# A change to a kernel

A Trainium2 kernel in Tile for eight cores. Each change is traced through the code before it is run; then its result is given, and at the end why.

## The inputs

From the reference program:

~~~python
kernel_name = 'mk_conv_preact_d1_conv_nchw384_r2_6287c4'
_drawn_inputs = setup_float32
def setup_float32(seed: int=0):
    np.random.seed(seed)
    _w = jnp.asarray
    def _rec_inputs():
        import jax
        import jax.numpy as jnp
        _gk = jax.random.key(0)
        x = -0.0001538 + 1 * jax.random.normal(jax.random.fold_in(_gk, 1), (16, 192, 32, 32), jnp.float32)
        return x
    x = _rec_inputs()
    def _L0_conv_setup():
        import jax, jax.numpy as jnp
        import numpy as np
        DIM = 192
        DIM_HEAD = 32
        NUM_HEAD = DIM // DIM_HEAD
        SCALE = DIM_HEAD ** (-0.5)
        key = jax.random.key(0)
        k1, k2, k3, k4 = jax.random.split(key, 4)
        x = jax.random.normal(k1, (16, DIM, 32, 32), dtype=jnp.float32)
        qkv_w = jax.random.normal(k2, (3 * DIM, DIM), dtype=jnp.float32) * DIM ** (-0.5)
        proj_w = jax.random.normal(k3, (DIM, DIM), dtype=jnp.float32) * DIM ** (-0.5)
        proj_b = jax.random.normal(k4, (DIM,), dtype=jnp.float32) * 0.01
        return {'x': x, 'qkv_w': qkv_w, 'proj_w': proj_w, 'proj_b': proj_b}
    _L0_conv_all = _L0_conv_setup()
    _L0_conv_in = {k: v for k, v in _L0_conv_all.items() if k in ('qkv_w', 'proj_w', 'proj_b')}
    del _L0_conv_all
    return {'x': x, 'L0_conv_qkv_w': _L0_conv_in['qkv_w'], 'L0_conv_proj_w': _L0_conv_in['proj_w'], 'L0_conv_proj_b': _L0_conv_in['proj_b']}
def setup_float32(seed=0):
    import zlib
    import numpy as np
    out = dict(_drawn_inputs(seed))
    spreads = {}
    factors = {'L0_conv_proj_b': 6.007}
    for name, (base, spread) in spreads.items():
        noise = np.random.default_rng([zlib.crc32(name.encode()), seed]).standard_normal(out[name].shape)
        drawn = base * np.exp(spread * noise) if base else spread * noise
        out[name] = jnp.asarray(drawn.astype(out[name].dtype))
    for name, factor in factors.items():
        out[name] = (out[name] * factor).astype(out[name].dtype)
    return out
def setup_inputs():
    return {k: jnp.asarray(v).astype(jnp.bfloat16) for k, v in setup_float32(0).items()}
~~~

## The kernel

This version passes the check below.

~~~python
import numpy as np
import ml_dtypes
from concourse import mybir
from concourse.libnrt import PhysicalAddress, get_dma_mask_from_physical, logical_to_physical_core_id
BF16 = mybir.dt.bfloat16
F32 = mybir.dt.float32
ACT = mybir.ActivationFunctionType
ALU = mybir.AluOpType
AX = mybir.AxisListType
ENG = mybir.EngineType
NB = 2
H = 96
N = 1024
QC = 256
KB = 8
NG = 8
SINGLE = 43
PAIRED = ((1, 3, 5, 7),) + ((3, 5, 7),) * 4 + ((1, 5, 7),) * 2 + ((3, 5),)
UNPAIRED = tuple(tuple(k for k in range(8) if k not in p and k + 1 not in p) for p in PAIRED)
ND = tuple(3 * (len(p) + len(u)) for p, u in zip(PAIRED, UNPAIRED))
SCALE = 32 ** -0.5
EPS = 1e-5
def input_shard_spec():
    return {"x": (("core_a", "core_b", "hbm"), None, None, None)}
def _constants():
    bf = np.zeros((128, 128 + 96), np.float32)
    bf[:, 0:128] = np.eye(128)
    for j in range(3):
        bf[:, 128 + 42 * j:128 + 42 * j + (10, 10, 12)[j]] = 1.0
    g = np.zeros((128, 2 * 96 + 32), np.float32)
    for p in range(128):
        for c in range(192):
            if c // 6 == p // 4:
                g[p, c] = 1.0 / 6.0
    g[96:128, 192:224] = np.eye(32)
    return np.concatenate([bf.astype(ml_dtypes.bfloat16), g.view(ml_dtypes.bfloat16)], axis=1)
def kernel(tc, ins, outs):
    nc = tc.nc
    x, wqkv, wp, pb = (ins["x"], ins["L0_conv_qkv_w"], ins["L0_conv_proj_w"], ins["L0_conv_proj_b"])
    out = outs[0]
    cst_d = nc.inline_tensor(_constants(), name="cst")
    xv = x.rearrange("b (h p) a w -> b p h (a w)", h=2)
    outv = out.rearrange("(r b) (h p) a w -> b h p r (a w)", b=2, h=2)
    with (
        tc.sbuf_pool(name="const", bufs=1) as cp,
        tc.sbuf_pool(name="big", bufs=1) as bp,
        tc.sbuf_pool(name="work", bufs=2) as wk,
        tc.sbuf_pool(name="ptp", bufs=8) as ptp,
        tc.sbuf_pool(name="psp", bufs=4) as psp,
        tc.psum_pool(name="sps", bufs=2) as sps,
        tc.psum_pool(name="odps", bufs=1) as odps,
        tc.psum_pool(name="otps", bufs=1) as otps,
    ):
        recv = [bp.tile([H, 8, 512], BF16, name=f"recv{g}") for g in range(NG)]
        with tc.collective(
            replica_groups=[list(range(8))], shared_outs=[r[:] for r in recv], sems=NG
        ) as cc:
          with tc.manual_schedule():
            xt = [bp.tile([H, 2, N], BF16, name=f"x{b}") for b in range(NB)]
            wn = cp.tile([H, 6, 192], BF16, name="wn")
            wpn = cp.tile([H, 2, 192], BF16, name="wpn")
            cst = cp.tile([128, 224 + 448], BF16, name="cst_s")
            cbf = cst[:, 0:224]
            cg = cst[:, 224:672].bitcast(F32)
            pbt = cp.tile([H, 2], BF16, name="pbt")
            xs = [bp.tile([128, 1536], BF16, name=f"xs{b}") for b in range(NB)]
            epst = cp.tile([H, 1], F32, name="epst")
            nc.gpsimd.memset(epst[:], EPS)
            zero = cp.tile([128, 512], BF16, name="zero")
            nc.vector.memset(zero[:], 0.0)
            nc.scalar.preload_act_table_set("natural_log_exp_and_others")
            xsv = x.rearrange("b c a w -> b (c a w)").rearrange("b (p f) -> b p f", p=128)
            nc.sync.dma_start(out=xs[0][:], in_=xsv[0])
            nc.scalar.dma_start(out=cst[:], in_=cst_d[:, :])
            nc.sync.dma_start(out=wn[:].rearrange("p k c -> p (k c)"), in_=wqkv.rearrange("(p k) c -> p (k c)", p=H))
            nc.sync.dma_start(out=xt[0][:], in_=xv[0])
            nc.sync.dma_start(out=wpn[:].rearrange("p k c -> p (k c)"), in_=wp.rearrange("(p k) c -> p (k c)", p=H))
            nc.sync.dma_start(out=xs[1][:], in_=xsv[1])
            nc.sync.dma_start(out=xt[1][:], in_=xv[1])
            nc.sync.dma_start(out=pbt[:], in_=pb.rearrange("(k p) -> p k", p=H))
            ident = cbf[:H, 0:96]
            wt = cp.tile([128, 2, 576], BF16, name="wt")
            nc.gpsimd.memset(wt[H:128], 0.0)
            wpt = cp.tile([H, 2, 192], BF16, name="wpt")
            xn = [bp.tile([128, 2, N], BF16, name=f"xn{b}") for b in range(NB)]
            for b in range(NB):
                nc.gpsimd.memset(xn[b][H:128], 0.0)
            gstat = [bp.tile([128, 2, 2], F32, name=f"gs{b}") for b in range(NB)]
            bst = [bp.tile([128, 3, 6], F32, name=f"bst{b}") for b in range(NB)]
            def gn_stats(b, c):
                nc.vector.bn_stats(out=bst[b][:, c, :], in_=xs[b][:, c * 512:(c + 1) * 512])
            def gn_aggr(b, n):
                m = gstat[b][:, 0, :]
                nc.vector.bn_aggr(out=m, in_=bst[b][:, 0:n])
                nc.vector.scalar_tensor_tensor(out=m[:, 1:2], in0=m[:, 0:1], scalar=m[:, 0:1], in1=m[:, 1:2],
                                               op0=ALU.mult, op1=ALU.add)
            def gn_sums_act(b):
                junk = wk.tile([128, 2, 512], BF16, name="gnjunk", bufs=1)
                m = gstat[b][:, 1, :]
                nc.scalar.activation(out=junk[:, 0], in_=xs[b][:, 1024:1536], func=ACT.Copy, scale=1.0 / 1024, accum_out=m[:, 0:1])
                nc.scalar.activation(out=junk[:, 1], in_=xs[b][:, 1024:1536], func=ACT.Square, scale=1.0 / 32, accum_out=m[:, 1:2])
            def gn_coeffs(b):
                ps = otps.tile([H, 2, 2, 2], F32, name="oth")
                n = 2 if b == 0 else 1
                for hh in range(2):
                    nc.tensor.matmul(out=ps[:, hh, 0:n, :].rearrange("p n k -> p (n k)"), lhsT=cg[:, hh * 96:hh * 96 + 96],
                                     rhs=gstat[b][:, 0:n, :].rearrange("p n k -> p (n k)"), start=True, stop=True)
                gm = wk.tile([H, 2, 2], F32, name="gm")
                if n == 2:
                    nc.vector.tensor_reduce(out=gm[:], in_=ps[:].rearrange("p h n k -> p h k n"), axis=AX.X, op=ALU.add)
                else:
                    nc.vector.tensor_scalar(out=gm[:], in0=ps[:, :, 0, :], scalar1=1.5, scalar2=None, op0=ALU.mult)
                var = wk.tile([H, 2], F32, name="gnvar")
                for hh in range(2):
                    nc.vector.scalar_tensor_tensor(out=var[:, hh:hh + 1], in0=gm[:, hh, 0:1], scalar=gm[:, hh, 0:1],
                                                   in1=gm[:, hh, 1:2], op0=ALU.mult, op1=ALU.subtract)
                rs = wk.tile([H, 2], F32, name="gnrs")
                nc.vector.tensor_scalar(out=var[:], in0=var[:], scalar1=-1.0, scalar2=0.0, op0=ALU.mult, op1=ALU.max)
                if b == 0:
                    lg = wk.tile([H, 2], F32, name="gnln")
                    nc.scalar.activation(out=lg[:], in_=var[:], func=ACT.Ln, bias=epst[:, 0:1])
                    nc.scalar.activation(out=rs[:], in_=lg[:], func=ACT.Exp, scale=-0.5)
                else:
                    half = wk.tile([H, 2], F32, name="gnhalf")
                    nc.gpsimd.memset(half[:], -0.5)
                    nc.gpsimd.tensor_scalar(out=var[:], in0=var[:], scalar1=EPS, scalar2=None, op0=ALU.add)
                    nc.gpsimd.tensor_tensor(out=rs[:], in0=var[:], in1=half[:], op=ALU.pow)
                nb = wk.tile([H, 2], F32, name="gnnb")
                if b == 0:
                    nc.vector.scalar_tensor_tensor(out=nb[:], in0=gm[:, :, 0], scalar=-1.0, in1=rs[:], op0=ALU.mult, op1=ALU.mult)
                else:
                    nc.gpsimd.tensor_tensor(out=nb[:], in0=gm[:, :, 0], in1=rs[:], op=ALU.mult)
                    nc.gpsimd.tensor_scalar(out=nb[:], in0=nb[:], scalar1=-1.0, scalar2=None, op0=ALU.mult)
                return rs, nb
            def gn_apply(eng, b, hh, rs, nb, c0, c1):
                eng.tensor_scalar(out=xn[b][0:H, hh, c0:c1], in0=xt[b][:, hh, c0:c1],
                                  scalar1=rs[:, hh:hh + 1], scalar2=nb[:, hh:hh + 1], op0=ALU.mult, op1=ALU.add)
            kt = [[bp.tile([H, 2, QC], BF16, name=f"kt{b}_{c}") for c in range(4)] for b in range(NB)]
            qt = [[bp.tile([H, 2, QC], BF16, name=f"qt{b}_{c}") for c in range(4)] for b in range(NB)]
            vt = [[bp.tile([128, 2, 192], BF16, name=f"vt{b}_{c}") for c in range(4)] for b in range(NB)]
            def qk_mm(ps, b, c, w0):
                for hh in range(2):
                    for ch in range(2):
                        nc.tensor.matmul(out=ps[:, hh * QC:(hh + 1) * QC],
                                         lhsT=wt[:, ch, w0 + hh * 96:w0 + hh * 96 + 96],
                                         rhs=xn[b][:, ch, c * QC:(c + 1) * QC], start=ch == 0, stop=ch == 1)
            def k_item(b, c):
                ps = otps.tile([H, 512], F32, name="oth")
                qk_mm(ps, b, c, 192)
                nc.vector.tensor_copy(out=kt[b][c][:].rearrange("p h q -> p (h q)"), in_=ps[:])
            def q_item(b, c):
                ps = otps.tile([H, 512], F32, name="oth")
                qk_mm(ps, b, c, 0)
                nc.vector.tensor_copy(out=qt[b][c][:].rearrange("p h q -> p (h q)"), in_=ps[:])
            def v_item(b, pr):
                ps = otps.tile([128, 2, 256], F32, name="oth")
                for k in range(2):
                    t0 = (pr * 2 + k) * 128
                    for ch in range(2):
                        nc.tensor.matmul(out=ps[:, k, 0:192], lhsT=xn[b][:, ch, t0:t0 + 128],
                                         rhs=wt[:, ch, 384:576], start=ch == 0, stop=ch == 1)
                nc.vector.tensor_copy(out=vt[b][pr][:], in_=ps[:, :, 0:192])
            def unit(u):
                return u // 32, (u // 8) % 4, u % 8
            s_tiles, p_tiles, ps_tiles, od_tiles, at_tiles = {}, {}, {}, {}, {}
            def qk(u):
                b, c, kb = unit(u)
                st = sps.tile([128, 3, 2, QC], F32, name="sps")
                s_tiles[u] = st
                for hh in range(2):
                    for j in range(3):
                        nc.tensor.matmul(out=st[:, j, hh, :],
                                         lhsT=kt[b][kb // 2][32 * j:32 * j + 32, hh, (kb % 2) * 128:(kb % 2) * 128 + 128],
                                         rhs=qt[b][c][32 * j:32 * j + 32, hh, :], start=True, stop=True)
            def expo(u):
                pt = ptp.tile([128, 3, 2, QC], BF16, name="pt")
                p_tiles[u] = pt
                nc.scalar.activation(out=pt[:].rearrange("p a b c -> p (a b c)"),
                                     in_=s_tiles[u][:].rearrange("p a b c -> p (a b c)"), func=ACT.Exp, scale=SCALE)
            def pair_add(u):
                t = psp.tile([128, 3, 512], BF16, name="psum2")
                ps_tiles[u] = t
                nc.vector.tensor_tensor(out=t[:].rearrange("p a b -> p (a b)"),
                                        in0=p_tiles[u - 1][:].rearrange("p a b c -> p (a b c)"),
                                        in1=p_tiles[u][:].rearrange("p a b c -> p (a b c)"), op=ALU.add)
            dq = []
            dcount = {}
            def av(u):
                b, c, kb = unit(u)
                g = u // 8
                if kb == 0:
                    od_tiles[g] = odps.tile([128, 512], F32, name="od")
                    dcount[g] = 0
                od = od_tiles[g]
                v = vt[b][kb // 2]
                def d_one():
                    if dq:
                        src, j = dq.pop(0)
                        nc.tensor.matmul(out=od[96:128, :], lhsT=cbf[:, 128 + 32 * j:160 + 32 * j], rhs=src(j),
                                         start=dcount[g] == 0, stop=dcount[g] == ND[g] - 1, skip_group_check=True,
                                         tile_position=(0, 96))
                        dcount[g] += 1
                if kb in UNPAIRED[g]:
                    dq.extend((lambda j: p_tiles[u][:, j].rearrange("p a b -> p (a b)"), j) for j in range(3))
                elif kb in PAIRED[g]:
                    dq.extend((lambda j: ps_tiles[u][:, j, :], j) for j in range(3))
                for hh in range(2):
                    d_one()
                    for j in range(3):
                        h = hh * 3 + j
                        nc.tensor.matmul(out=od[32 * j:32 * j + 32, hh * QC:(hh + 1) * QC],
                                         lhsT=v[:, kb % 2, 32 * h:32 * h + 32],
                                         rhs=p_tiles[u][:, j, hh, :], start=(kb == 0 and hh == 0),
                                         stop=(kb == 7), skip_group_check=True, tile_position=(0, 32 * j))
                while kb == 7 and dq:
                    d_one()
            ods_tiles, rt_tiles, rb_tiles = {}, {}, {}
            def od_copy(g):
                t = wk.tile([128, 512], F32, name="ods")
                ods_tiles[g] = t
                nc.vector.tensor_copy(out=t[:], in_=od_tiles[g][:])
            def recip(g):
                tp = otps.tile([128, 4, 32], F32, name="oth")
                for k in range(4):
                    nc.tensor.transpose(out=tp[:, k, :], in_=ods_tiles[g][96:128, k * 128:(k + 1) * 128],
                                        identity=cg[96:128, 192:224])
                rt = wk.tile([128, 4, 3], BF16, name="rt")
                with nc.allow_low_precision(reason="bf16 softmax denominators"):
                    nc.vector.reciprocal(out=rt[:], in_=tp[:, :, 0:30:10])
                re = wk.tile([128, 4, 3, 32], BF16, name="re")
                nc.vector.tensor_copy(out=re[:], in_=rt[:].unsqueeze(3).broadcast_to([128, 4, 3, 32]))
                rt_tiles[g] = re
            def norm(g):
                rb = otps.tile([H, 512], F32, name="oth")
                rt = rt_tiles[g]
                for k in range(4):
                    nc.tensor.matmul(out=rb[:, k * 128:(k + 1) * 128],
                                     lhsT=rt[:, k].rearrange("p a b -> p (a b)"),
                                     rhs=cbf[:, 0:128], start=True, stop=True)
                at = wk.tile([H, 2, QC], BF16, name="at", bufs=3)
                at_tiles[g] = at
                nc.vector.tensor_tensor(out=at[:].rearrange("p h q -> p (h q)"), in0=ods_tiles[g][0:96, :], in1=rb[:], op=ALU.mult)
            def proj(g):
                b, c = g // 4, g % 4
                ps = otps.tile([H, 2, QC], F32, name="oth")
                for oh in range(2):
                    for ih in range(2):
                        nc.tensor.matmul(out=ps[:, oh, :], lhsT=wpt[:, ih, oh * 96:oh * 96 + 96],
                                         rhs=at_tiles[g][:, ih, :], start=ih == 0, stop=ih == 1)
                y = bp.tile([H, 2, QC], BF16, name=f"y{g}")
                for oh in range(2):
                    nc.vector.scalar_tensor_tensor(out=y[:, oh, :], in0=ps[:, oh, :], scalar=pbt[:, oh:oh + 1],
                                                   in1=xt[b][:, oh, c * QC:(c + 1) * QC], op0=ALU.add, op1=ALU.add)
                return y
            def send(g, y):
                b, c = g // 4, g % 4
                yf = y[:].rearrange("p h q -> p (h q)")
                for arm in tc.SwitchCoreId([ENG.Pool, ENG.SP], n=128):
                    base = arm.logical - arm.logical % 8
                    r = arm.logical % 8
                    if r:
                        dst = PhysicalAddress.from_phys(logical_to_physical_core_id(base))
                        cc.remote_dma(recv[g][:, r, :], yf, remote_sem=cc.sems[g], pid=dst.pnc, routing_id=dst.rid,
                                      dma_engine_mask=get_dma_mask_from_physical(arm.pa.phys, dst.phys))
                    else:
                        inc = sum(get_dma_mask_from_physical(logical_to_physical_core_id(base + k), arm.pa.phys).bit_count()
                                  for k in range(1, 8))
                        if g == 0:
                            cc.wait_entry_barrier(synchronizes=[recv[0][:]])
                        for h in range(2):
                            nc.sync.dma_start(out=outv[b, h, :, 0, c * QC:(c + 1) * QC], in_=y[:, h, :])
                        cc.wait_inc(cc.sems[g], inc, acquire=[recv[g][:]])
                        rv = recv[g][:].rearrange("p r (h q) -> p r h q", h=2)
                        for h in range(2):
                            nc.sync.dma_start(out=outv[b, h, :, 1:8, c * QC:(c + 1) * QC], in_=rv[:, 1:8, h, :])
            def copy_w(eng, ch, c0, c1, tp):
                n = (c1 - c0) // 6
                eng(out=wt[0:H, ch, c0:c1].rearrange("c (p k) -> c p k", k=6),
                    in_=tp[:, ch, 0:576].rearrange("c (k p) -> c p k", k=6)[:, c0 // 6:c1 // 6, :])
            def warm(n):
                for _ in range(n):
                    nc.tensor.matmul(out=wps[:], lhsT=zero[:, 0:128], rhs=zero[:], start=True, stop=True)
            wps = odps.tile([128, 512], F32, name="od")
            warm(9)
            tp = sps.tile([H, 3, 1024], BF16, name="sps")
            gn_stats(0, 0)
            gn_sums_act(0)
            gn_stats(0, 1)
            gn_aggr(0, 2)
            for ch in range(2):
                for k in range(6):
                    nc.tensor.transpose(out=tp[:, ch, k * 96:(k + 1) * 96], in_=wn[:, k, ch * 96:(ch + 1) * 96],
                                        identity=ident)
            for ch in range(2):
                copy_w(nc.scalar.copy, ch, 0, 384, tp)
            rs, nb = gn_coeffs(0)
            warm(7)
            gn_apply(nc.vector, 0, 0, rs, nb, 0, 256)
            nc.scalar.activation(out=xn[0][0:H, 1, 0:256], in_=xt[0][:, 1, 0:256], func=ACT.Identity, scale=rs[:, 1:2], bias=nb[:, 1:2])
            for ch in range(2):
                copy_w(nc.scalar.copy, ch, 384, 576, tp)
            pk = [sps.tile([H, 512], F32, name="sps") for _ in range(2)]
            qk_mm(pk[0], 0, 0, 192)
            qk_mm(pk[1], 0, 0, 0)
            warm(3)
            nc.scalar.copy(out=kt[0][0][:].rearrange("p h q -> p (h q)"), in_=pk[0][:])
            gn_apply(nc.vector, 0, 0, rs, nb, 256, 512)
            gn_apply(nc.vector, 0, 1, rs, nb, 256, 512)
            nc.vector.tensor_copy(out=qt[0][0][:, 0, :], in_=pk[1][:, 0:256])
            nc.scalar.copy(out=qt[0][0][:, 1, :], in_=pk[1][:, 256:512])
            for hh in range(2):
                gn_apply(nc.vector, 0, hh, rs, nb, 512, 1024)
            def wp_item():
                tp2 = otps.tile([H, 2, 192], BF16, name="oth")
                for k in range(2):
                    for ch in range(2):
                        nc.tensor.transpose(out=tp2[:, ch, k * 96:(k + 1) * 96], in_=wpn[:, k, ch * 96:(ch + 1) * 96],
                                            identity=ident)
                for ch in range(2):
                    nc.vector.tensor_copy(out=wpt[:, ch, :].rearrange("c (p k) -> c p k", k=2),
                                          in_=tp2[:, ch, :].rearrange("c (k p) -> c p k", k=2))
            items = {}
            def at_period(i, f, *a):
                items.setdefault(i, []).append((f, a))
            for i, it in ((0, (k_item, 0, 1)), (1, (v_item, 0, 0)), (2, (k_item, 0, 2)), (3, (k_item, 0, 3)),
                          (4, (v_item, 0, 1)), (5, (q_item, 0, 1)), (6, (v_item, 0, 2)), (7, (wp_item,)),
                          (8, (v_item, 0, 3)), (10, (q_item, 0, 2)), (15, (q_item, 0, 3))):
                at_period(i, *it)
            for k in range(3):
                at_period(5 + k, gn_stats, 1, k)
            at_period(8, gn_aggr, 1, 3)
            for i in (1, 2):
                at_period(i, warm, 2)
            co = {}
            def coeffs1():
                co[1] = gn_coeffs(1)
            def apply1(hh):
                gn_apply(nc.gpsimd, 1, hh, co[1][0], co[1][1], 0, N)
            at_period(9, coeffs1)
            at_period(9, apply1, 0)
            at_period(9, apply1, 1)
            for i, it in ((16, (k_item, 1, 0)), (17, (q_item, 1, 0)), (18, (k_item, 1, 1)), (23, (k_item, 1, 2)),
                          (24, (k_item, 1, 3)), (25, (v_item, 1, 0)), (26, (v_item, 1, 1)),
                          (31, (v_item, 1, 2)), (32, (q_item, 1, 1)), (33, (v_item, 1, 3)), (41, (q_item, 1, 2)), (47, (q_item, 1, 3))):
                at_period(i, *it)
            NU = NG * 8
            avs = {i: [i - 3] for i in range(3, SINGLE)}
            avs.update({i: [i - 4, i - 3] for i in range(SINGLE + 1, NU - 1, 2)})
            avs.update({NU - 1: [NU - 4], NU: [NU - 3, NU - 2], NU + 1: [NU - 1]})
            qk(0)
            for i in range(NU + 2):
                if i + 1 < NU:
                    qk(i + 1)
                if i < NU:
                    expo(i)
                early = i < SINGLE
                g = i // 8 - 1
                if 8 <= i < NU and i % 8 == 3 + early:
                    recip(g)
                if early and i % 8 == 3:
                    for f, a in items.pop(i, []):
                        f(*a)
                if 8 <= i < NU and not early and i % 8 == 5:
                    send(g, proj(g))
                for u in avs.get(i, []):
                    av(u)
                    if u % 8 == 7:
                        od_copy(u // 8)
                if 8 <= i < NU and i % 8 == 4 + early:
                    norm(g)
                if early and 8 <= i and i % 8 == 6:
                    send(g, proj(g))
                for f, a in items.pop(i, []):
                    f(*a)
                if 0 < i <= NU and (i - 1) % 8 in PAIRED[(i - 1) // 8]:
                    pair_add(i - 1)
            recip(NG - 1)
            norm(NG - 1)
            send(NG - 1, proj(NG - 1))
~~~

## The check

Each version is built for the chip and then run in the instruction-level simulator with its race detector on. The run must end, and the outputs must be finite and agree with the reference within bounds. A version can fail by a data race, a semaphore race, a deadlock, NaN or inf, wrong values, a read of memory that it has not written, or a refusal by the build. The simulator fills memory that was never written with NaN and refuses most reads of bytes that still belong to an earlier tile. Tile gives a tile its slot at its first write; tiles of one tag take their slots in the order in which the code first writes them, while other ready work may be reordered; a deadlock over slots is found when the kernel is built.

## Change 1, to the kernel above

~~~diff
--- before.py
+++ after.py
@@ -1,6 +1,6 @@
 import numpy as np
 import ml_dtypes
-from concourse import mybir
+from concourse import bass, mybir
 from concourse.libnrt import PhysicalAddress, get_dma_mask_from_physical, logical_to_physical_core_id
 BF16 = mybir.dt.bfloat16
 F32 = mybir.dt.float32
@@ -20,6 +20,7 @@
 ND = tuple(3 * (len(p) + len(u)) for p, u in zip(PAIRED, UNPAIRED))
 SCALE = 32 ** -0.5
 EPS = 1e-5
+LIMIT = 78.0
 def input_shard_spec():
     return {"x": (("core_a", "core_b", "hbm"), None, None, None)}
 def _constants():
@@ -65,6 +66,12 @@
             pbt = cp.tile([H, 2], BF16, name="pbt")
             xs = [bp.tile([128, 1536], BF16, name=f"xs{b}") for b in range(NB)]
             epst = cp.tile([H, 1], F32, name="epst")
+            ones = cp.tile([H, 128], F32, name="ones")
+            mask = cp.tile([H, 3], F32, name="mask")
+            nc.gpsimd.memset(ones[:], 1.0)
+            nc.gpsimd.memset(mask[:], 0.0)
+            for j in range(3):
+                nc.gpsimd.memset(mask[32 * j:32 * j + 32, j:j + 1], 1.0)
             nc.gpsimd.memset(epst[:], EPS)
             zero = cp.tile([128, 512], BF16, name="zero")
             nc.vector.memset(zero[:], 0.0)
@@ -135,31 +142,56 @@
             def gn_apply(eng, b, hh, rs, nb, c0, c1):
                 eng.tensor_scalar(out=xn[b][0:H, hh, c0:c1], in0=xt[b][:, hh, c0:c1],
                                   scalar1=rs[:, hh:hh + 1], scalar2=nb[:, hh:hh + 1], op0=ALU.mult, op1=ALU.add)
-            kt = [[bp.tile([H, 2, QC], BF16, name=f"kt{b}_{c}") for c in range(4)] for b in range(NB)]
-            qt = [[bp.tile([H, 2, QC], BF16, name=f"qt{b}_{c}") for c in range(4)] for b in range(NB)]
-            vt = [[bp.tile([128, 2, 192], BF16, name=f"vt{b}_{c}") for c in range(4)] for b in range(NB)]
+            kta = bp.tile([H, NB, 2, N], BF16, name="kta")
+            qta = bp.tile([H, NB, 2, N], BF16, name="qta")
+            vta = bp.tile([128, NB, 2, KB, 96], BF16, name="vta")
+            ata = bp.tile([H, 2, NB, 2, N], BF16, name="ata")
+            kmax = bp.tile([H, NB, 4], F32, name="kmax")
+            qmax = bp.tile([H, NB, 4], F32, name="qmax")
+            scales = bp.tile([128, 10], F32, name="scales")
             def qk_mm(ps, b, c, w0):
                 for hh in range(2):
                     for ch in range(2):
                         nc.tensor.matmul(out=ps[:, hh * QC:(hh + 1) * QC],
                                          lhsT=wt[:, ch, w0 + hh * 96:w0 + hh * 96 + 96],
                                          rhs=xn[b][:, ch, c * QC:(c + 1) * QC], start=ch == 0, stop=ch == 1)
+            def evac(dst, b, c, mx, ps):
+                nc.vector.tensor_scalar(out=dst[:, b, :, c * QC:(c + 1) * QC], in0=ps.rearrange("p (h q) -> p h q", h=2),
+                                        scalar1=1.0, scalar2=0.0, op0=ALU.mult, op1=ALU.abs_max, accum_out=mx[:, b, c:c + 1])
             def k_item(b, c):
                 ps = otps.tile([H, 512], F32, name="oth")
                 qk_mm(ps, b, c, 192)
-                nc.vector.tensor_copy(out=kt[b][c][:].rearrange("p h q -> p (h q)"), in_=ps[:])
+                evac(kta, b, c, kmax, ps[:])
             def q_item(b, c):
                 ps = otps.tile([H, 512], F32, name="oth")
                 qk_mm(ps, b, c, 0)
-                nc.vector.tensor_copy(out=qt[b][c][:].rearrange("p h q -> p (h q)"), in_=ps[:])
-            def v_item(b, pr):
+                evac(qta, b, c, qmax, ps[:])
+            def bound_mm(ps, b, c, k0, k1):
+                n = k1 - k0
+                prod = wk.tile([H, 3, n], F32, name=f"prod{n}")
+                nc.vector.scalar_tensor_tensor(out=prod[:], in0=mask[:].unsqueeze(2).broadcast_to([H, 3, n]),
+                                               scalar=qmax[:, b, c:c + 1],
+                                               in1=kmax[:, b, k0:k1].unsqueeze(1).broadcast_to([H, 3, n]),
+                                               op0=ALU.mult, op1=ALU.mult)
+                nc.tensor.matmul(out=ps, lhsT=ones[:], rhs=prod[:].rearrange("p a b -> p (a b)"), start=True, stop=True)
+            def bound_scale(ps, col):
+                mx = wk.tile([128, 1], F32, name="bmax")
+                nc.vector.tensor_reduce(out=mx[:], in_=ps, axis=AX.X, op=ALU.max)
+                nc.vector.tensor_scalar(out=scales[:, col:col + 1], in0=mx[:], scalar1=LIMIT / SCALE, scalar2=SCALE,
+                                        op0=ALU.is_lt, op1=ALU.mult)
+            def v_item(b, pr, *bounds):
                 ps = otps.tile([128, 2, 256], F32, name="oth")
                 for k in range(2):
                     t0 = (pr * 2 + k) * 128
                     for ch in range(2):
                         nc.tensor.matmul(out=ps[:, k, 0:192], lhsT=xn[b][:, ch, t0:t0 + 128],
                                          rhs=wt[:, ch, 384:576], start=ch == 0, stop=ch == 1)
-                nc.vector.tensor_copy(out=vt[b][pr][:], in_=ps[:, :, 0:192])
+                for col, c, k0, k1 in bounds:
+                    bound_mm(ps[:, 0, 192:192 + 3 * (k1 - k0)], b, c, k0, k1)
+                nc.vector.tensor_copy(out=vta[:, b, :, 2 * pr:2 * pr + 2, :].rearrange("p h k c -> p k h c"),
+                                      in_=ps[:, :, 0:192].rearrange("p k (h c) -> p k h c", h=2))
+                for col, c, k0, k1 in bounds:
+                    bound_scale(ps[:, 0, 192:192 + 3 * (k1 - k0)], col)
             def unit(u):
                 return u // 32, (u // 8) % 4, u % 8
             s_tiles, p_tiles, ps_tiles, od_tiles, at_tiles = {}, {}, {}, {}, {}
@@ -170,13 +202,15 @@
                 for hh in range(2):
                     for j in range(3):
                         nc.tensor.matmul(out=st[:, j, hh, :],
-                                         lhsT=kt[b][kb // 2][32 * j:32 * j + 32, hh, (kb % 2) * 128:(kb % 2) * 128 + 128],
-                                         rhs=qt[b][c][32 * j:32 * j + 32, hh, :], start=True, stop=True)
+                                         lhsT=kta[32 * j:32 * j + 32, b, hh, kb * 128:kb * 128 + 128],
+                                         rhs=qta[32 * j:32 * j + 32, b, hh, c * QC:(c + 1) * QC], start=True, stop=True)
             def expo(u):
                 pt = ptp.tile([128, 3, 2, QC], BF16, name="pt")
                 p_tiles[u] = pt
+                b, c, kb = unit(u)
+                col = min(kb // 2, 2) if u < 8 else 2 + c if b == 0 else 6 + c
                 nc.scalar.activation(out=pt[:].rearrange("p a b c -> p (a b c)"),
-                                     in_=s_tiles[u][:].rearrange("p a b c -> p (a b c)"), func=ACT.Exp, scale=SCALE)
+                                     in_=s_tiles[u][:].rearrange("p a b c -> p (a b c)"), func=ACT.Exp, scale=scales[:, col:col + 1])
             def pair_add(u):
                 t = psp.tile([128, 3, 512], BF16, name="psum2")
                 ps_tiles[u] = t
@@ -192,7 +226,6 @@
                     od_tiles[g] = odps.tile([128, 512], F32, name="od")
                     dcount[g] = 0
                 od = od_tiles[g]
-                v = vt[b][kb // 2]
                 def d_one():
                     if dq:
                         src, j = dq.pop(0)
@@ -207,9 +240,8 @@
                 for hh in range(2):
                     d_one()
                     for j in range(3):
-                        h = hh * 3 + j
                         nc.tensor.matmul(out=od[32 * j:32 * j + 32, hh * QC:(hh + 1) * QC],
-                                         lhsT=v[:, kb % 2, 32 * h:32 * h + 32],
+                                         lhsT=vta[:, b, hh, kb, 32 * j:32 * j + 32],
                                          rhs=p_tiles[u][:, j, hh, :], start=(kb == 0 and hh == 0),
                                          stop=(kb == 7), skip_group_check=True, tile_position=(0, 32 * j))
                 while kb == 7 and dq:
@@ -219,8 +251,9 @@
                 t = wk.tile([128, 512], F32, name="ods")
                 ods_tiles[g] = t
                 nc.vector.tensor_copy(out=t[:], in_=od_tiles[g][:])
-            def recip(g):
-                tp = otps.tile([128, 4, 32], F32, name="oth")
+            def recip(g, bounds=()):
+                tpb = otps.tile([128, 512], F32, name="oth")
+                tp = tpb[:, 0:128].rearrange("p (k d) -> p k d", k=4)
                 for k in range(4):
                     nc.tensor.transpose(out=tp[:, k, :], in_=ods_tiles[g][96:128, k * 128:(k + 1) * 128],
                                         identity=cg[96:128, 192:224])
@@ -230,6 +263,9 @@
                 re = wk.tile([128, 4, 3, 32], BF16, name="re")
                 nc.vector.tensor_copy(out=re[:], in_=rt[:].unsqueeze(3).broadcast_to([128, 4, 3, 32]))
                 rt_tiles[g] = re
+                for n, (b, c, col) in enumerate(bounds):
+                    bound_mm(tpb[:, 128 + 16 * n:140 + 16 * n], b, c, 0, 4)
+                    bound_scale(tpb[:, 128 + 16 * n:140 + 16 * n], col)
             def norm(g):
                 rb = otps.tile([H, 512], F32, name="oth")
                 rt = rt_tiles[g]
@@ -237,16 +273,17 @@
                     nc.tensor.matmul(out=rb[:, k * 128:(k + 1) * 128],
                                      lhsT=rt[:, k].rearrange("p a b -> p (a b)"),
                                      rhs=cbf[:, 0:128], start=True, stop=True)
-                at = wk.tile([H, 2, QC], BF16, name="at", bufs=3)
-                at_tiles[g] = at
-                nc.vector.tensor_tensor(out=at[:].rearrange("p h q -> p (h q)"), in0=ods_tiles[g][0:96, :], in1=rb[:], op=ALU.mult)
-            def proj(g):
+                b, c = g // 4, g % 4
+                nc.vector.tensor_tensor(out=ata[:, 0, b, :, c * QC:(c + 1) * QC],
+                                        in0=ods_tiles[g][0:96, :].rearrange("p (h q) -> p h q", h=2),
+                                        in1=rb[:].rearrange("p (h q) -> p h q", h=2), op=ALU.mult)
+            def proj(g, slot):
                 b, c = g // 4, g % 4
                 ps = otps.tile([H, 2, QC], F32, name="oth")
                 for oh in range(2):
                     for ih in range(2):
                         nc.tensor.matmul(out=ps[:, oh, :], lhsT=wpt[:, ih, oh * 96:oh * 96 + 96],
-                                         rhs=at_tiles[g][:, ih, :], start=ih == 0, stop=ih == 1)
+                                         rhs=ata[:, bass.ds(slot, 1), b, ih, c * QC:(c + 1) * QC], start=ih == 0, stop=ih == 1)
                 y = bp.tile([H, 2, QC], BF16, name=f"y{g}")
                 for oh in range(2):
                     nc.vector.scalar_tensor_tensor(out=y[:, oh, :], in0=ps[:, oh, :], scalar=pbt[:, oh:oh + 1],
@@ -299,17 +336,22 @@
             nc.scalar.activation(out=xn[0][0:H, 1, 0:256], in_=xt[0][:, 1, 0:256], func=ACT.Identity, scale=rs[:, 1:2], bias=nb[:, 1:2])
             for ch in range(2):
                 copy_w(nc.scalar.copy, ch, 384, 576, tp)
+            gn_apply(nc.vector, 0, 0, rs, nb, 256, 512)
+            gn_apply(nc.vector, 0, 1, rs, nb, 256, 512)
             pk = [sps.tile([H, 512], F32, name="sps") for _ in range(2)]
             qk_mm(pk[0], 0, 0, 192)
+            evac(kta, 0, 0, kmax, pk[0][:])
             qk_mm(pk[1], 0, 0, 0)
-            warm(3)
-            nc.scalar.copy(out=kt[0][0][:].rearrange("p h q -> p (h q)"), in_=pk[0][:])
-            gn_apply(nc.vector, 0, 0, rs, nb, 256, 512)
-            gn_apply(nc.vector, 0, 1, rs, nb, 256, 512)
-            nc.vector.tensor_copy(out=qt[0][0][:, 0, :], in_=pk[1][:, 0:256])
-            nc.scalar.copy(out=qt[0][0][:, 1, :], in_=pk[1][:, 256:512])
+            evac(qta, 0, 0, qmax, pk[1][:])
+            pk1 = otps.tile([H, 512], F32, name="oth")
+            qk_mm(pk1, 0, 1, 192)
             for hh in range(2):
-                gn_apply(nc.vector, 0, hh, rs, nb, 512, 1024)
+                nc.scalar.activation(out=xn[0][0:H, hh, 512:1024], in_=xt[0][:, hh, 512:1024], func=ACT.Identity,
+                                     scale=rs[:, hh:hh + 1], bias=nb[:, hh:hh + 1])
+            warm(2)
+            bound_mm(wps[:, 0:3], 0, 0, 0, 1)
+            evac(kta, 0, 1, kmax, pk1[:])
+            bound_scale(wps[:, 0:3], 0)
             def wp_item():
                 tp2 = otps.tile([H, 2, 192], BF16, name="oth")
                 for k in range(2):
@@ -322,9 +364,9 @@
             items = {}
             def at_period(i, f, *a):
                 items.setdefault(i, []).append((f, a))
-            for i, it in ((0, (k_item, 0, 1)), (1, (v_item, 0, 0)), (2, (k_item, 0, 2)), (3, (k_item, 0, 3)),
-                          (4, (v_item, 0, 1)), (5, (q_item, 0, 1)), (6, (v_item, 0, 2)), (7, (wp_item,)),
-                          (8, (v_item, 0, 3)), (10, (q_item, 0, 2)), (15, (q_item, 0, 3))):
+            for i, it in ((0, (v_item, 0, 0, (1, 0, 1, 2))), (1, (k_item, 0, 2)), (2, (k_item, 0, 3)),
+                          (3, (v_item, 0, 1, (2, 0, 2, 4))), (4, (q_item, 0, 1)), (5, (v_item, 0, 2)),
+                          (6, (v_item, 0, 3, (3, 1, 0, 4))), (7, (wp_item,)), (10, (q_item, 0, 2)), (15, (q_item, 0, 3))):
                 at_period(i, *it)
             for k in range(3):
                 at_period(5 + k, gn_stats, 1, k)
@@ -340,9 +382,55 @@
             at_period(9, apply1, 0)
             at_period(9, apply1, 1)
             for i, it in ((16, (k_item, 1, 0)), (17, (q_item, 1, 0)), (18, (k_item, 1, 1)), (23, (k_item, 1, 2)),
-                          (24, (k_item, 1, 3)), (25, (v_item, 1, 0)), (26, (v_item, 1, 1)),
-                          (31, (v_item, 1, 2)), (32, (q_item, 1, 1)), (33, (v_item, 1, 3)), (41, (q_item, 1, 2)), (47, (q_item, 1, 3))):
+                          (24, (k_item, 1, 3)), (25, (v_item, 1, 0)), (26, (v_item, 1, 1, (6, 0, 0, 4))),
+                          (31, (v_item, 1, 2)), (32, (q_item, 1, 1)), (33, (v_item, 1, 3)), (34, (q_item, 1, 2)),
+                          (39, (q_item, 1, 3))):
                 at_period(i, *it)
+            bounds = {12: [(0, 2, 4)], 20: [(0, 3, 5)], 36: [(1, 1, 7), (1, 2, 8)], 43: [(1, 3, 9)]}
+            projs = {47: 0, 49: 1, 53: 5, 54: 2, 55: 3, 57: 4, 61: 6}
+            flag = cp.tile([1, 1], mybir.dt.int32, name="flag")
+            def fallback():
+                qf = qta[:].rearrange("p b h n -> p (b h n)")
+                kf = kta[:].rearrange("p b h n -> p (b h n)")
+                vf = vta[:].rearrange("p b h k c -> p (b h k c)")
+                af = ata[:, 1].rearrange("p b h n -> p (b h n)")
+                with tc.For_i(0, 2 * NB, 1) as bh, tc.For_i(0, KB, 1) as qb:
+                    q0 = bh * N + qb * 128
+                    fq = cp.tile([H, 128], BF16, name="fq")
+                    fk = cp.tile([H, N], BF16, name="fk")
+                    fv = cp.tile([128, KB * 96], BF16, name="fv")
+                    nc.vector.tensor_copy(out=fq[:], in_=qf[:, bass.ds(q0, 128)])
+                    nc.vector.tensor_copy(out=fk[:], in_=kf[:, bass.ds(bh * N, N)])
+                    nc.vector.tensor_copy(out=fv[:], in_=vf[:, bass.ds(bh * (KB * 96), KB * 96)])
+                    oo = otps.tile([H, 512], F32, name="oth")
+                    for j in range(3):
+                        r = slice(32 * j, 32 * j + 32)
+                        st = sps.tile([128, 3, 512], F32, name="sps")
+                        for k in range(2):
+                            nc.tensor.matmul(out=st[:, k, :], lhsT=fq[r, :],
+                                             rhs=fk[r, k * 512:(k + 1) * 512], start=True, stop=True)
+                        sv = st[:, 0:2, :].rearrange("p a b -> p (a b)")
+                        nm = wk.tile([128, 1], F32, name="fnm")
+                        nc.vector.tensor_reduce(out=nm[:], in_=sv, axis=AX.X, op=ALU.max)
+                        nc.vector.tensor_scalar(out=nm[:], in0=nm[:], scalar1=-SCALE, scalar2=None, op0=ALU.mult)
+                        den = wk.tile([128, 1], F32, name="fden")
+                        pr = ptp.tile([128, 3, 512], BF16, name="pt")
+                        pv = pr[:, 0:2, :].rearrange("p a b -> p (a b)")
+                        nc.scalar.activation(out=pv, in_=sv, func=ACT.Exp, scale=SCALE, bias=nm[:, 0:1], accum_out=den[:, 0:1])
+                        nc.vector.reciprocal(out=den[:], in_=den[:])
+                        nc.vector.tensor_scalar(out=pv, in0=pv, scalar1=den[:, 0:1], scalar2=None, op0=ALU.mult)
+                        tb = st[:, 2, :].bitcast(BF16)
+                        for k in range(KB):
+                            nc.tensor.transpose(out=tb[:, k * 128:(k + 1) * 128], in_=pv[:, k * 128:(k + 1) * 128],
+                                                identity=cbf[:, 0:128])
+                        px = psp.tile([128, 3, 512], BF16, name="psum2")
+                        pxv = px[:, 0:2, :].rearrange("p a b -> p (a b)")
+                        nc.vector.tensor_copy(out=pxv, in_=tb)
+                        for k in range(KB):
+                            nc.tensor.matmul(out=oo[r, 0:128], lhsT=fv[:, k * 96 + 32 * j:k * 96 + 32 * j + 32],
+                                             rhs=pxv[:, k * 128:(k + 1) * 128], start=k == 0, stop=k == KB - 1,
+                                             skip_group_check=True, tile_position=(0, 32 * j))
+                    nc.vector.tensor_copy(out=af[:, bass.ds(q0, 128)], in_=oo[:, 0:128])
             NU = NG * 8
             avs = {i: [i - 3] for i in range(3, SINGLE)}
             avs.update({i: [i - 4, i - 3] for i in range(SINGLE + 1, NU - 1, 2)})
@@ -354,26 +442,32 @@
                 if i < NU:
                     expo(i)
                 early = i < SINGLE
+                if i == 45:
+                    low = wk.tile([1, 1], F32, name="low")
+                    nc.vector.tensor_reduce(out=low[:], in_=scales[0:1, :], axis=AX.X, op=ALU.min)
+                    nc.vector.tensor_scalar(out=flag[:], in0=low[:], scalar1=SCALE / 2, scalar2=None, op0=ALU.is_lt)
+                if i == 46:
+                    slot = nc.values_load(flag[0:1, 0:1], min_val=0, max_val=1)
+                    with tc.If(slot > 0, preferred_fallthrough_block=False):
+                        fallback()
                 g = i // 8 - 1
                 if 8 <= i < NU and i % 8 == 3 + early:
-                    recip(g)
+                    recip(g, bounds.get(i, ()))
                 if early and i % 8 == 3:
                     for f, a in items.pop(i, []):
                         f(*a)
-                if 8 <= i < NU and not early and i % 8 == 5:
-                    send(g, proj(g))
+                if i in projs:
+                    send(projs[i], proj(projs[i], slot))
                 for u in avs.get(i, []):
                     av(u)
                     if u % 8 == 7:
                         od_copy(u // 8)
                 if 8 <= i < NU and i % 8 == 4 + early:
                     norm(g)
-                if early and 8 <= i and i % 8 == 6:
-                    send(g, proj(g))
                 for f, a in items.pop(i, []):
                     f(*a)
                 if 0 < i <= NU and (i - 1) % 8 in PAIRED[(i - 1) // 8]:
                     pair_add(i - 1)
             recip(NG - 1)
             norm(NG - 1)
-            send(NG - 1, proj(NG - 1))
+            send(NG - 1, proj(NG - 1, slot))
~~~

### Trace

1. Hunks in order.
- Import of `bass`; `LIMIT = 78.0`.
- New `ones` [96,128] and `mask` [96,3] in F32, set on GpSimd.
- `kt`/`qt`/`vt` lists become single tiles `kta`, `qta`, `vta`; new `ata` (two slots on dim 1), `kmax`, `qmax`, `scales` [128,10].
- `evac` copies PSUM to SBUF with `accum_out`; `bound_mm` and `bound_scale` use spare PSUM columns of existing tiles.
- `qk`, `av` and `norm` are re-indexed; `expo` takes its scale from `scales`; `recip` gets a one-bank tile `tpb`; `proj` takes a register `slot`.
- The prologue is reordered, with a new `pk1` in tag "oth".
- The item table moves; `bounds`, `projs`, `flag` and `fallback` are new.
- The main loop gains i=45 and i=46 work, and sends follow `projs`.

2. Who writes each `scales` column before `expo` reads it? `col = min(kb // 2, 2) if u < 8 else 2 + c if b == 0 else 6 + c`. For u=0..7 the columns are 0,0,1,1,2,2,2,2.
- Column 0: prologue `bound_scale(wps[:, 0:3], 0)`, before `expo(0)`.
- Column 1: item 0, read at i=2.
- Column 2: item 3, popped at i=3, read at i=4.
- Column 3: item 6, read at i=8.
- Columns 4 and 5: recip at i=12 and 20 (both `i % 8 == 4` while early), read at 16 and 24.
- Column 6: item 26, read at 32.
- Columns 7 and 8: i=36 (early, 36%8=4), read at 40 and 48.
- Column 9: i=43, where early is False and 43%8=3, so `recip(4)` runs; read at 56.
All ten are written, so the `low` reduction at i=45 reads only written bytes.

3. Do the bounds have their maxima? Column 1 needs `kmax[0,1]`: prologue `evac(kta, 0, 1, kmax, pk1[:])`. Column 2 needs chunks 2 and 3: items 1 and 2. Column 3 needs `qmax[0,1]`: item 4. Column 4: q item 10. Column 5: item 15. Column 6: items 16, 17, 18, 23, 24. Columns 7 and 8: items 32 and 34, before 36. Column 9: item 39, before 43. Each writer precedes its reader.

4. Are K, Q and V present? `qk(4)` is issued at i=3 with kta columns 512:640, chunk 2 from item 1. `qk(6)` at i=5 needs chunk 3 from item 2. `qk(8)` at i=7 needs q chunk 1 from item 4. `qk(48)` at 47 and `qk(56)` at 55 need items 34 and 39. `av(0)` at 3 uses V pair 0 from item 0; `av(2)` at 5 uses pair 1 from item 3; `av(4)` at 7 uses item 5; `av(6)` at 9 uses item 6. For b=1, `av(38)` is no earlier than 41, after item 33. In `vta`, column `32*j` of half hh is old column 96*hh+32*j, the same head.

5. Does `evac` store |k| rather than k? Its text is `scalar1=1.0, scalar2=0.0, op0=ALU.mult, op1=ALU.abs_max, accum_out=...`. If op1 acted elementwise, the stored K and Q would lose their signs and the result would be wrong. If op1 is the accumulator's reduction, with 0.0 as its start, the output is x*1.0 and `mx` is the largest magnitude. The Trainium skill speaks of a `tensor_scalar` form that writes its accumulator but does not say which role op1 takes. No other reduction operator is given to the call; the printed form fits op1 as the reduction. This stays a residual risk. The instruction has one PSUM input and an SBUF output, which is legal.

6. Is the bound matmul legal and sound? `lhsT=ones` is [96,128] and rhs is [96,3n], so 128 partitions get each head slot's sum over 32 channels. `qmax` covers both halves, so the sum bounds both heads. Its `start=True` falls in a bank holding finished V, transposed or warm-up data. The Trainium skill's PSUM page says such a start clears has_written bits over the bank but not data, and every earlier group is finished. Columns 192:204 fit in 256; in `tpb`, 128:140 and 144:156 fit in 512. PE writes and DVE reads of one bank are kept apart by tracking within the tile.

7. What does the real data give for the bound? The weights have variance 1/192 and x is normalised, so q and k are near unit normal. The largest of 512 magnitudes is about 3.1. 32 × 9.6 × 0.177 is about 54, with a spread of a few units over heads and chunks. That is under 78, so every column is SCALE, `low` is SCALE, `flag` is 0 and `slot` is 0. The exponent is then as before.

8. Prologue slots. `tp` takes one "sps" slot and is last read by `copy_w(..., 384, 576, tp)`; `pk[0]` and `pk[1]` then fit two slots. `pk1` takes the single "oth" slot after `gn_coeffs` freed it, and `evac` reads it before the next "oth" tile at item 0. `wps` is read by `bound_scale` before `av(0)` opens "od" at i=3; the warms at 1 and 2 write it again and Tile orders them.

9. Can the fallback starve for slots at i=46? `qk(47)` holds one "sps" slot; `expo(46)` has already read the other. The three `st` tiles reuse that free slot one after another, each finished before the next. A strict rotation would want the slot of 47, whose reader follows the block; Tile allocates from a free pool. "oth" is free: `norm(4)` was at 44. "pt": tiles 42..46 are live, five of eight, since `avs[46]` is [42, 43]. "psum2": only pair 41 is still queued, one of four. The fallback does not touch "od".

10. Fallback contents. Offsets `bh * N` and `bh * (KB * 96)` match the flattened layouts. `tb` is 1024 BF16, one bank; `oo[r, 0:128]` starts in separate quadrants. The loops must build though not taken; the printed operands look legal.

11. Dynamic `proj`. `ata[:, bass.ds(slot, 1), b, ih, ...]` has free dims 1×256 against an output of 256: equal counts. At run time slot 0 is read. Writers: norm(0..3) by 37, norm(4) at 44 before proj at 57, norm(5) at 52 before 53, norm(6) at 60 before 61. `slot` is loaded at 46 from the int32 `flag` written at 45, before the first use at 47.

12. Sends. The order is 0,1,5,2,3,4,6,7 on every core. `wait_entry_barrier` at g=0 still comes first, each g keeps its own semaphore and `y{g}`, and no wait lost its increment.

13. Space. recv 65536, x and xn 16384, xs 6144, y 8192, pt 24576, psum2 12288, new large tiles 38912, fallback 3840, the rest about 17 KiB: near 193 KB of roughly 208 KiB usable. PSUM tags remain 6+1+1 banks.

14. Weighing. No printed line breaks an order or a shape. The riskiest new access is the register-indexed read of `ata`, closed by `slot` being 0 and `norm` writing slot 0 first. What remains open is the role of op1 in `evac`, then acceptance of the conditional loop nest. The forecast is a pass.

Verdict before the run: it passes the check (chance of passing: 72 in 100).

### Result

The version deadlocked.

~~~text
concourse.bass_interp.DeadlockException: Deadlock detected!
Tile sps_1411 (needed by I-1379, BassTileConditionalBlock from kernel.py::451) is waiting for a slot of tag 'sps' (without tag= or offset=, a tile's tag is its name) of pool 'sps' (bufs=2); only 1 of that tag's slots is held (by sps_1356), but this control-flow block can't start until as many are free as its body uses.
If the tiles on a line above must be live at the same time, raise bufs= for their tag or give some of them another tag.
Core 0, ins I-1499, InstMatmult from kernel.py::232 deadlocked waiting for instruction I-1379, BassTileConditionalBlock from kernel.py::451 to start in instruction I-1499
Core 0, ins I-1500, InstMatmult from kernel.py::243 deadlocked waiting for instruction I-1499, InstMatmult from kernel.py::232 to start in instruction I-1500
Core 0, ins I-1501, InstMatmult from kernel.py::243 deadlocked waiting for instruction I-1499, InstMatmult from kernel.py::232 to start in instruction I-1501
Core 0, ins I-1501, InstMatmult from kernel.py::243 deadlocked waiting for instruction I-1500, InstMatmult from kernel.py::243 to start in instruction I-1501
Core 0, ins I-1502, InstMatmult from kernel.py::243 deadlocked waiting for instruction I-1500, InstMatmult from kernel.py::243 to start in instruction I-1502
Core 0, ins I-1503, InstMatmult from kernel.py::232 deadlocked waiting for instruction I-1502, InstMatmult from kernel.py::243 to start in instruction I-1503
Core 0, ins I-1503, InstMatmult from kernel.py::232 deadlocked waiting for instruction I-1499, InstMatmult from kernel.py::232 to start in instruction I-1503
Core 0, ins I-1503, InstMatmult from kernel.py::232 deadlocked waiting for instruction I-1500, InstMatmult from /op
~~~

## Trying a fix

The message says that the block at I-1379 needs 'sps' slots (bufs=2), that sps_1356 holds one, and that the block cannot start until as many are free as its body uses. The new `st = sps.tile(...)` stands inside `for j in range(3)`, so the body uses both slots. At i=46, `qk(i + 1)` has filled the tile of unit 47, very likely sps_1356, and its reader `expo(47)` comes after the block: neither can go first. The listed matmuls queue behind the block; the message is cut at its end. Step 9 wrongly reused one free slot. The body must need one slot. One `st` before the j loop supplies it without moving the main loop. 'pt' has 5 of 8 held and 'psum2' 1 of 4, so their three uses fit.

~~~diff
--- before.py
+++ after.py
@@ -404,7 +404,7 @@
                     nc.vector.tensor_copy(out=fv[:], in_=vf[:, bass.ds(bh * (KB * 96), KB * 96)])
                     oo = otps.tile([H, 512], F32, name="oth")
+                    st = sps.tile([128, 3, 512], F32, name="sps")
                     for j in range(3):
                         r = slice(32 * j, 32 * j + 32)
-                        st = sps.tile([128, 3, 512], F32, name="sps")
                         for k in range(2):
                             nc.tensor.matmul(out=st[:, k, :], lhsT=fq[r, :],
~~~

The body now names one 'sps' tile, and `expo(46)` frees that slot before the block. Each j rewrites the same banks after the last `Exp` and the last copy of `tb`, which Tile orders as accesses to one tile. 'pt' and 'psum2' fit exactly, 5+3 of 8 and 1+3 of 4, with no slot to spare; space does not grow. The open risks are the role of `op1` in `evac` and the register-indexed `rhs`, which the deadlock may have hidden. Chance of passing: 73 in 100.

The patched version stopped with an error in the simulator.

~~~text
concourse.bass_interp.WorkerFailure: Worker process crashed during simulation: 1 (exit code 1), 2 (exit code 1), 3 (exit code 1), 4 (exit code 1), 5 (exit code 1), 6 (exit code 1), 7 (exit code 1), 8 (exit code 1)
Worker 1 raised NotImplementedError: DVE TensorScalarPtr wait:S[PE_88]>=34 out=[dt.bfloat16@kta_170_set:[[4096, 96], [1024, 2], [1, 256]], dt.float32@kmax_174_set:[[8, 96], [1, 1]]] in=[dt.float32@sps_237_set:[[512, 96], [1, 512]], 1, 0] op0=AluOpType.mult reverse0=False op1=AluOpType.abs_max reverse1=False apply_transpose=False is_tensor_scalar_addr=False is_scalar_tensor_tensor=False is_tensor_tensor_scan=False negate_second_output=False  update:S[DVE_88]++1 layer=timed_kernel: abs_max has no VectorE implementation on trn2 (neuron-cc rejects it); use GpSimd
(The other workers' errors are in this exception's `raised`, and on stderr.)
~~~

### A second try, on top of the first

The first fault is gone: no 'sps' slot is named, the program was built, and simulation began. A fault that it hid shows. Worker 1 stops at a VectorE TensorScalarPtr writing kta_170 and kmax_174 from sps_237 with `op1=AluOpType.abs_max`, which has no VectorE implementation on trn2. That is the new `evac`, first called on `pk[0][:]`; all four calls share it. The message advises GpSimd, but the source is PSUM, which GpSimd cannot read, as the Trainium skill's PSUM page states. A repair must store signed K and Q and supply the largest magnitude from VectorE operators. That magnitude is max(max(x), -min(x)): a copy, two `tensor_reduce` calls and one combination, using forms printed elsewhere. `abs_max` occurs nowhere else.

~~~diff
--- before.py
+++ after.py
@@ -157,6 +157,11 @@
                                          rhs=xn[b][:, ch, c * QC:(c + 1) * QC], start=ch == 0, stop=ch == 1)
             def evac(dst, b, c, mx, ps):
-                nc.vector.tensor_scalar(out=dst[:, b, :, c * QC:(c + 1) * QC], in0=ps.rearrange("p (h q) -> p h q", h=2),
-                                        scalar1=1.0, scalar2=0.0, op0=ALU.mult, op1=ALU.abs_max, accum_out=mx[:, b, c:c + 1])
+                nc.vector.tensor_copy(out=dst[:, b, :, c * QC:(c + 1) * QC], in_=ps.rearrange("p (h q) -> p h q", h=2))
+                lo = wk.tile([H, 1], F32, name="evlo")
+                hi = wk.tile([H, 1], F32, name="evhi")
+                nc.vector.tensor_reduce(out=lo[:], in_=ps, axis=AX.X, op=ALU.min)
+                nc.vector.tensor_reduce(out=hi[:], in_=ps, axis=AX.X, op=ALU.max)
+                nc.vector.scalar_tensor_tensor(out=mx[:, b, c:c + 1], in0=lo[:], scalar=-1.0, in1=hi[:],
+                                               op0=ALU.mult, op1=ALU.max)
             def k_item(b, c):
                 ps = otps.tile([H, 512], F32, name="oth")
~~~

The copy keeps signs, and the reductions read the same 512 columns, so each maximum equals the one intended. The [96,1] tiles add two tags of two small slots; space stays under the limit. The combination has both SBUF inputs starting at partition 0. The bound stays near 54 against 78, so the branch should stay untaken. The remaining risk is in parts not yet simulated: the branch, the register-indexed `rhs` and the sends after it. Chance of passing: 77 in 100.

The patched version passed the check.

The last run confirms the build, the untroubled order over slots and outputs within bounds; the patched version was not run on a chip. Both patches cure their faults. Given up are the second S slot across head slots in the fallback and the fused form of `evac`. With `slot` at 0, as step 7 expects, the fallback was built but its arithmetic was not tried. The second try's "all four calls share it" is false: `evac` has five calls, two in `k_item` and `q_item` and three in the prologue.

## Why change 1 failed

A conditional block is scheduled as one unit, so its body's slots must be free at entry, as the first message states. All of this stands in `tc.manual_schedule()`, where each engine keeps the written order and an `If` keeps its place, so here a reader written after the block cannot free one. Before the change there was no `tc.If`, and each S tile waited only for its own slot. The second rule is in the simulator's message: VectorE has no `abs_max` on trn2, and neuron-cc rejects it. The old evacuations were plain copies on VectorE and ScalarE.

On a chip. The build stops while the instructions are being ordered, so no program exists and nothing reaches a chip.

The trace in hindsight. Step 9 had the right facts and closed the question with "The three `st` tiles reuse that free slot one after another, each finished before the next" and "Tile allocates from a free pool". That assumes slots handed out one at a time inside the block. Setting the three `st` calls against one free slot of two would have shown the risk. The same step counted "pt" and "psum2" as held without setting the body's three tiles of each against the three free; these just fit.

Step 14 left the "sps" count off its open risks, and its "No printed line breaks an order or a shape" was false of the block at i=46. Step 5 rightly stopped at the `evac` call but asked only which role op1 takes, not whether VectorE has the operator at all. Its "which is legal" holds for the memories of the operands, not for the instruction. The runs never settle that role, since the call was refused and the patched version replaces it.

To carry over. When a conditional block is added under a tag whose slots are partly held at that point, count the slots the body uses under that tag, at most one for each tile it makes and never more than `bufs`, against the slots free at entry; a held slot whose last reader is kept behind the block, as the written order in `tc.manual_schedule()` keeps it here, cannot be counted as free. When an operator is new to a kernel, ask first whether the engine it is given to has it.
